# First-layer feature stage: PSUM tile layout, pool sizes and accumulation scratch reworked, with an extra PSUM pool for the later layers

A Trainium2 kernel in Tile, reviewed for correctness before it was run.

## The reference

~~~python
import numpy as np
import jax
import jax.numpy as jnp
def _softmax(x, axis=-1):
    return jax.nn.softmax(x, axis=axis)
def _gelu(x):
    return jax.nn.gelu(x, approximate=True)
def _silu(x):
    return jax.nn.silu(x)
def _sigmoid(x):
    return jax.nn.sigmoid(x)
def _layernorm(x, axis=-1, eps=1e-5):
    m = jnp.mean(x, axis=axis, keepdims=True)
    v = jnp.var(x, axis=axis, keepdims=True)
    return (x - m) / jnp.sqrt(v + eps)
def _scatter_add(tgt, idx, src, axis=0):
    return tgt.at[idx].add(src)
def _segment_sum(src, seg, n):
    return jax.ops.segment_sum(src, seg, n)
kernel_name = 'mk_adj_resnorm_d4_adj_64_a9a1d7'
def setup_inputs(seed: int = 0):
    np.random.seed(seed)
    _w = jnp.asarray
    def _rec_inputs():
        import jax
        import jax.numpy as jnp
        _gk = jax.random.key(seed)
        x = -0.0002928 + 1 * jax.random.normal(jax.random.fold_in(_gk, 1), (8, 2048, 64), jnp.float32)
        _w = (1.0 + jnp.arange(2048, dtype=jnp.float32)) ** -0.5
        _w = _w / _w.mean()
        _pij = jnp.clip(0.00195312 * _w[:, None] * _w[None, :], 0.0, 1.0)
        _a = jax.random.uniform(jax.random.fold_in(_gk, 2), (2048, 2048)) < _pij
        _a = jnp.logical_or(_a, jnp.swapaxes(_a, -1, -2))
        _a = jnp.logical_or(_a, jnp.eye(2048, dtype=bool))
        _af = _a.astype(jnp.float32)
        _af = _af / jnp.maximum(_af.sum(-1, keepdims=True), 1.0)
        adj = _af
        return x, adj
    x, adj = _rec_inputs()
    def _L0_gnn_setup():
        import jax, jax.numpy as jnp
        import numpy as np
        key = jax.random.key(seed)
        ks = jax.random.split(key, 5)
        B, N, IN, OUT, K, D = (32, 2048, 64, 64, 3, 16)
        x = jax.random.normal(ks[0], (B, N, IN), dtype=jnp.float32)
        A = jax.random.uniform(ks[1], (N, N), dtype=jnp.float32)
        A = A / jnp.sum(A, axis=-1, keepdims=True)
        embedding = jax.random.normal(ks[2], (N, D), dtype=jnp.float32) * 0.3
        weight = jax.random.normal(ks[3], (D, K, IN, OUT), dtype=jnp.float32) * 0.1
        bias = jax.random.normal(ks[4], (D, OUT), dtype=jnp.float32) * 0.1
        return {'x': x, 'A': A, 'embedding': embedding, 'weight': weight, 'bias': bias}
    _L0_gnn_all = _L0_gnn_setup()
    _L0_gnn_in = {k: v for k, v in _L0_gnn_all.items() if k in ('embedding', 'weight', 'bias', )}
    del _L0_gnn_all
    def _L1_gnn_setup():
        import jax, jax.numpy as jnp
        import numpy as np
        B, N, F, L = (4, 8192, 64, 2)
        key = jax.random.key(seed)
        k1, k2, k3 = jax.random.split(key, 3)
        x = jax.random.normal(k1, (B, N, F), dtype=jnp.float32)
        net_params = jax.random.normal(k2, (L * F * F,), dtype=jnp.float32)
        A = jax.random.normal(k3, (N, N), dtype=jnp.float32)
        return {'x': x, 't': 0, 'net_params': net_params, 'A': A}
    _L1_gnn_all = _L1_gnn_setup()
    _L1_gnn_in = {k: v for k, v in _L1_gnn_all.items() if k in ('net_params', )}
    del _L1_gnn_all
    def _L2_gnn_setup():
        import jax, jax.numpy as jnp
        import numpy as np
        B, N, F_IN, F_OUT = (65536, 17, 64, 64)
        key = jax.random.key(seed)
        k1, k2, k3, k4 = jax.random.split(key, 4)
        x = jax.random.normal(k1, (B, N, F_IN), dtype=jnp.float32)
        adj = jax.random.uniform(k2, (N, N), dtype=jnp.float32)
        adj = (adj + adj.T) * 0.5
        weight_self = jax.random.normal(k3, (F_IN, F_OUT), dtype=jnp.float32) * (1.0 / np.sqrt(F_IN))
        weight_neighbor = jax.random.normal(k4, (F_IN, F_OUT), dtype=jnp.float32) * (1.0 / np.sqrt(F_IN))
        bias = jnp.zeros((F_OUT,), dtype=jnp.float32)
        return {'x': x, 'adj': adj, 'weight_self': weight_self, 'weight_neighbor': weight_neighbor, 'bias': bias}
    _L2_gnn_all = _L2_gnn_setup()
    _L2_gnn_in = {k: v for k, v in _L2_gnn_all.items() if k in ('weight_self', 'weight_neighbor', 'bias', )}
    del _L2_gnn_all
    def _L3_gnn_setup():
        import jax, jax.numpy as jnp
        import numpy as np
        B, N, IN_SIZE, K, OUT = (32, 2048, 64, 2, 64)
        NUM_MATRICES = 2 * K + 1
        key = jax.random.key(seed)
        k1, k2, k3, k4 = jax.random.split(key, 4)
        inputs_and_state = jax.random.normal(k1, (B, N, IN_SIZE), dtype=jnp.float32)
        support0 = jax.random.uniform(k2, (N, N), dtype=jnp.float32) / N
        support1 = jax.random.uniform(k3, (N, N), dtype=jnp.float32) / N
        fan_in, fan_out = (IN_SIZE * NUM_MATRICES, OUT)
        std = 1.414 * np.sqrt(2.0 / (fan_in + fan_out))
        weight = jax.random.normal(k4, (fan_in, fan_out), dtype=jnp.float32) * std
        bias = jnp.zeros((OUT,), dtype=jnp.float32)
        return {'inputs_and_state': inputs_and_state, 'support0': support0, 'support1': support1, 'weight': weight, 'bias': bias}
    _L3_gnn_all = _L3_gnn_setup()
    _L3_gnn_in = {k: v for k, v in _L3_gnn_all.items() if k in ('weight', 'bias', )}
    del _L3_gnn_all
    return {
        "x": x,
        "adj": adj,
        "L0_gnn_embedding": _L0_gnn_in["embedding"],
        "L0_gnn_weight": _L0_gnn_in["weight"],
        "L0_gnn_bias": _L0_gnn_in["bias"],
        "L1_gnn_net_params": _L1_gnn_in["net_params"],
        "L2_gnn_weight_self": _L2_gnn_in["weight_self"],
        "L2_gnn_weight_neighbor": _L2_gnn_in["weight_neighbor"],
        "L2_gnn_bias": _L2_gnn_in["bias"],
        "L3_gnn_weight": _L3_gnn_in["weight"],
        "L3_gnn_bias": _L3_gnn_in["bias"],
    }
def reference(x, adj, L0_gnn_embedding, L0_gnn_weight, L0_gnn_bias, L1_gnn_net_params, L2_gnn_weight_self, L2_gnn_weight_neighbor, L2_gnn_bias, L3_gnn_weight, L3_gnn_bias):
    import jax
    import jax.numpy as jnp
    def _L0_gnn_ref(x, A, embedding, weight, bias):
        import jax, jax.numpy as jnp
        import numpy as np
        K = weight.shape[1]
        N = A.shape[-2]
        w = jnp.einsum('nd,dkio->nkio', embedding, weight)
        b = jnp.einsum('nd,do->no', embedding, bias)
        As = [jnp.eye(N, dtype=x.dtype)]
        if K > 1:
            As.append(A)
        for _ in range(2, K):
            As.append(2.0 * (A @ As[-1]) - As[-2])
        A_stack = jnp.stack(As, 0)
        x_g = jnp.einsum('knm,bmc->bnkc', A_stack, x)
        out = jnp.einsum('bnki,nkio->bno', x_g, w)
        return out + b
    def _L1_gnn_ref(x, t, net_params, A):
        import jax, jax.numpy as jnp
        import numpy as np
        B, N, F, L = (4, 8192, 64, 2)
        weights = net_params.reshape(L, F, F)
        z = x.reshape(-1, A.shape[1], F)
        for i in range(L):
            h = jnp.einsum('mn,bnf->bmf', A, z)
            z = jnp.einsum('bmf,fg->bmg', h, weights[i])
            z = jax.nn.relu(z)
        return z
    def _L2_gnn_ref(x, adj, weight_self, weight_neighbor, bias):
        import jax, jax.numpy as jnp
        import numpy as np
        B, N, F_IN, F_OUT = (65536, 17, 64, 64)
        out_self = jnp.einsum('bni,io->bno', x, weight_self)
        x_neighbors = jnp.einsum('nm,bmi->bni', adj, x)
        out_neighbors = jnp.einsum('bni,io->bno', x_neighbors, weight_neighbor)
        return out_self + out_neighbors + bias
    def _L3_gnn_ref(inputs_and_state, support0, support1, weight, bias):
        import jax, jax.numpy as jnp
        import numpy as np
        B, N, IN_SIZE, K, OUT = (32, 2048, 64, 2, 64)
        NUM_MATRICES = 2 * K + 1
        x0 = inputs_and_state
        x_stack = [x0]
        for support in (support0, support1):
            x1 = jnp.einsum('ij,bjk->bik', support, x0)
            x_stack.append(x1)
            x_prev, x_curr = (x0, x1)
            for _ in range(2, K + 1):
                x2 = 2.0 * jnp.einsum('ij,bjk->bik', support, x_curr) - x_prev
                x_stack.append(x2)
                x_prev, x_curr = (x_curr, x2)
        x_cat = jnp.concatenate(x_stack, axis=-1)
        out = jnp.einsum('bnf,fo->bno', x_cat, weight) + bias
        return out
    x = _layernorm(x + _L0_gnn_ref(x, adj, L0_gnn_embedding, L0_gnn_weight, L0_gnn_bias), axis=-1)
    x = _layernorm(x + _L1_gnn_ref(x, 0, L1_gnn_net_params, adj), axis=-1)
    x = _layernorm(x + _L2_gnn_ref(x, adj, L2_gnn_weight_self, L2_gnn_weight_neighbor, L2_gnn_bias), axis=-1)
    x = _layernorm(x + _L3_gnn_ref(x, adj, adj, L3_gnn_weight, L3_gnn_bias), axis=-1)
    return x
_drawn_inputs = setup_inputs
def setup_inputs(seed=0):
    import zlib
    import numpy as np
    out = dict(_drawn_inputs(seed))
    spreads = {'L2_gnn_bias': (0.0, 0.1), 'L3_gnn_bias': (0.0, 0.1)}
    factors = {}
    for name, (base, spread) in spreads.items():
        noise = np.random.default_rng([zlib.crc32(name.encode()), seed]).standard_normal(out[name].shape)
        drawn = base * np.exp(spread * noise) if base else spread * noise
        out[name] = jnp.asarray(drawn.astype(out[name].dtype))
    for name, factor in factors.items():
        out[name] = (out[name] * factor).astype(out[name].dtype)
    return out
~~~

## The kernel before

This version failed with a data race:

~~~text
PsumBankConflict: PSUM bank conflict (core 0): PE WRITE(y1_1086) and the earlier PE WRITE(y1_1086) both use PSUM bank 5, partitions 0-31, and nothing orders them: the earlier instruction is PE instruction #426 and engine PE is only synchronized with PE instructions through #412. PSUM collision: two Tensor Engine matmuls from different row tiles (stationary operands at SBUF partitions 64 and 0, tiling mode 64x128) write the same PSUM bank quadrant (partitions 0-127 and 0-127) without ordering. The PE array runs different row tiles of one tiling mode concurrently; on trn2 this is NRT error 1004 (PSUM_COLLISION) at 4 or more fp32 columns per matmul and silently wrong sums at 1-2 columns. Order the two with a semaphore wait, or put them on different banks. (neuron-cc's scheduler fences such pairs, in a pass concourse does not run; Tile serializes the accesses to each PSUM bank.)
Prior Instruction I-1088 :  PE Matmult wait:S[DMASW4_49]>=48 out=[dt.float32@y1_1086_set+256:[[512, 128], [1, 256]]] in=[dt.float32@wn_106_set+196864:[[3072, 64], [1, 256]], dt.float32@xT_1076_set+32768:[[512, 64], [1, 128]]] start_tensor_calc=True stop_tensor_calc=False tile_size=(64, 128) tile_position=(64, 0) 
Current Instruction I-1089 :  PE Matmult out=[dt.float32@y1_1086_set:[[512, 128], [1, 256]]] in=[dt.float32@wn_106_set+256:[[3072, 64], [1, 256]], dt.float32@xT_1076_set:[[512, 64], [1, 128]]] start_tensor_calc=True stop_tensor_calc=False tile_size=(64, 128) tile_position=(0, 0) 
~~~

~~~python
from contextlib import ExitStack
import concourse.bass as bass
import concourse.tile as tile
from concourse import mybir
from concourse.bass import ts
from concourse.masks import make_identity
from concourse._compat import with_exitstack
F32 = mybir.dt.float32
AF = mybir.ActivationFunctionType
ALU = mybir.AluOpType
AX = mybir.AxisListType
PSUM = bass.MemoryType.PSUM
DRAM = bass.MemoryType.DRAM
P = 128
EPS = 1e-5
GW = 512
TG = GW // P
A11, A12, A22, S1, S2, S3, S4 = range(7)
class Pump:
    def __init__(self):
        self.jobs = []
        self.rate = 1
        self.gate = None
        self.owed = 0
    def add(self, gen):
        self.jobs.append(gen)
    def mark(self):
        self.gate = self.jobs[-1] if self.jobs else None
    def pass_mark(self):
        while self.gate in self.jobs:
            self.step(1)
    def step(self, n=1):
        self.owed += n
        n, self.owed = int(self.owed), self.owed - int(self.owed)
        while n > 0 and self.jobs:
            try:
                next(self.jobs[0])
                n -= 1
            except StopIteration:
                self.jobs.pop(0)
    def drain(self):
        while self.jobs:
            self.step(1)
@with_exitstack
def kernel_body(
    ctx: ExitStack,
    tc: tile.TileContext,
    x: bass.AP,
    xT: bass.AP,
    blocks: bass.AP,
    emb: bass.AP,
    embT: bass.AP,
    w_l0: bass.AP,
    b_l0: bass.AP,
    w_l1: bass.AP,
    w_self: bass.AP,
    w_neigh: bass.AP,
    b_l2: bass.AP,
    w_l3: bass.AP,
    b_l3: bass.AP,
    out: bass.AP,
):
    nc = tc.nc
    N, BF = x.shape
    D = emb.shape[1]
    F = b_l0.shape[1]
    B = BF // F
    NT = N // P
    NG = N // GW
    NP = B // 2
    DQ = D // 4
    BLK = TG * GW
    big = ctx.enter_context(tc.tile_pool(name="big", bufs=1))
    const = ctx.enter_context(tc.tile_pool(name="const", bufs=1))
    small = ctx.enter_context(tc.tile_pool(name="small", bufs=1))
    ring = ctx.enter_context(tc.tile_pool(name="ring", bufs=4))
    ring2 = None
    sums = ctx.enter_context(tc.tile_pool(name="sums", bufs=1))
    dram = ctx.enter_context(tc.tile_pool(name="dram", bufs=1, space=DRAM))
    t1T = dram.tile([NP, P, N], F32, tag="t1T", name="t1T")
    pump = Pump()
    first = ExitStack()
    xy = big.tile([P, NT, 2, BF], F32, tag="xy", name="xy")
    x_v = x.rearrange("(t p) c -> p t c", p=P)
    out_v = out.rearrange("(t p) c -> p t c", p=P)
    comb = [dram.tile([8, P, BLK], F32, tag=f"comb{q}", name=f"comb{q}") for q in range(7)]
    def slice_chunk(ns, j):
        a = ring.tile([P, NG, TG * P], F32, tag="a", name="a")
        nc.sync.dma_start(a, blocks[:, j, :, ns].rearrange("i p m n -> p i (m n)"))
        return a
    chunks = {}
    for j in range(NG):
        chunks[0, j] = slice_chunk(0, j)
        tq = slice(j * TG, (j + 1) * TG)
        nc.scalar.dma_start(xy[:, tq, 0, :], x_v[:, tq, :])
    ident = const.tile([P, P], F32, tag="ident", name="ident")
    make_identity(nc, ident)
    W1A, W1B, W2N, W2S, W3X, W3A, W3AA = range(7)
    wd = const.tile([P, 7, P], F32, tag="wd", name="wd")
    b2 = const.tile([P, F], F32, tag="b2", name="b2")
    b3 = const.tile([P, F], F32, tag="b3", name="b3")
    def xcol(slot, t, p):
        return xy[:, t, slot, ts(p, 2 * F)]
    loads = 0
    def load(q, s):
        nonlocal loads
        loads += 1
        a = (ring if ring2 is None or loads % 3 else ring2).tile([P, TG, TG, P], F32, tag="a", name="a")
        if q in (A11, A12, A22) and s < 4:
            i, j = {A11: (0, 0), A12: (0, 2), A22: (2, 2)}[q]
            nc.sync.dma_start(a, blocks[i + s // 2, j + s % 2])
        else:
            nc.sync.dma_start(a, comb[q][s].rearrange("p (n m c) -> p n m c", n=TG, m=TG))
        return a
    def product(src, feature, between=None, rate=1):
        def quarter(h, c):
            return xy[:, h * NT // 2 : (h + 1) * NT // 2, src, c * 4 * F : (c + 1) * 4 * F]
        def add(out, a, b, op=ALU.add):
            nc.vector.tensor_tensor(out, a, b, op)
            return out
        def new_t():
            return sums.tile([P, NT // 2, 4 * F], F32, tag="T", name="T", bufs=3)
        def new_c():
            return sums.tile([P, 4, GW], F32, tag="C", name="C", bufs=4)
        def inner(q, b, finish):
            b11, b12, b21, b22 = (
                b[:, hm * TG : (hm + 1) * TG, ts(hc, 2 * F)] for hm in range(2) for hc in range(2)
            )
            def new():
                return sums.tile([P, TG, 2 * F], F32, tag="t", name="t", bufs=5)
            t1 = add(new(), b12, b11, ALU.subtract)
            t2 = add(new(), b22, t1, ALU.subtract)
            t3 = add(new(), b22, b12, ALU.subtract)
            t4 = add(new(), b21, t2, ALU.subtract)
            def mul(ps, s, xb, start, stop=True):
                a = load(q, s)
                for m in range(TG):
                    nc.tensor.matmul(
                        ps, xb[:, m, :], a[:, :, m, :], start=(start and m == 0),
                        stop=(m == TG - 1), skip_group_check=True,
                    )
                pump.step(pump.rate)
            def bank(n):
                return p_mm.tile([P, GW], F32, tag="mm", name=f"mm{n}")
            pa, pb = bank("a"), bank("b")
            mul(pa, 0, b11, True)
            p1 = sums.tile([P, GW], F32, tag="p1", name="p1")
            nc.scalar.copy(p1, pa)
            mul(pb, 5, t2, True)
            u2 = add(sums.tile([P, GW], F32, tag="u2", name="u2"), pb, p1)
            mul(pa, 1, b21, False)
            finish(0, pa, None)
            mul(pb, 6, t3, False)
            u3 = add(sums.tile([P, GW], F32, tag="u3", name="u3"), pb, p1)
            pc = bank("c")
            mul(pc, 4, t1, True)
            finish(3, pc, u3)
            mul(pb, 3, t4, False)
            finish(2, pb, p1)
            mul(pc, 7, b22, False)
            finish(1, pc, u2)
        def fresh(c):
            def finish(blk, ps, plus):
                if plus is None:
                    nc.scalar.copy(c[:, blk, :], ps)
                else:
                    add(c[:, blk, :], ps, plus)
            return finish
        def onto(c, base):
            def finish(blk, ps, plus):
                if plus is None:
                    add(c[:, blk, :], ps, base[:, blk, :])
                else:
                    tmp = sums.tile([P, GW], F32, tag="tmp", name="tmp", bufs=2)
                    add(tmp, ps, plus)
                    add(c[:, blk, :], tmp, base[:, blk, :])
            return finish
        def hand_over(c, ih, ch):
            for blk in range(4):
                pump.add(feature(2 * ih + blk // 2, 2 * ch + blk % 2, c[:, blk, :]))
        b11, b12, b21, b22 = (quarter(h, c) for h in range(2) for c in range(2))
        pump.pass_mark()
        u, v = new_c(), new_c()
        inner(A11, b11, fresh(u))
        t1 = add(new_t(), b12, b11, ALU.subtract)
        inner(S1, t1, fresh(v))
        pump.drain()
        pump.rate = rate
        if between is not None:
            between()
        t2 = add(new_t(), b22, t1, ALU.subtract)
        c = new_c()
        inner(A12, b21, onto(c, u))
        hand_over(c, 0, 0)
        inner(S2, t2, onto(u, u))
        c = new_c()
        add(c, u, v)
        inner(S4, b22, onto(c, c))
        hand_over(c, 0, 1)
        pump.mark()
        t3 = add(new_t(), b22, b12, ALU.subtract)
        add(t2, b21, t2, ALU.subtract)
        inner(S3, t3, onto(u, u))
        add(v, v, u)
        hand_over(v, 1, 1)
        inner(A22, t2, onto(u, u))
        hand_over(u, 1, 0)
    def to_nodes(dst, pool, tiles, p, hT):
        pt = pool.tile([P, TG, P], F32, tag="pt", name="pt_n")
        for k in range(TG):
            nc.tensor.transpose(pt[:, k, :], hT[:, ts(k, P)], ident)
        nc.scalar.copy(xy[:, tiles, dst, ts(p, 2 * F)], pt)
    def layernorm(i, c, slot, bias=None, store=False):
        cols = slice(c * BF // 2, (c + 1) * BF // 2)
        tiles = slice(i * TG, (i + 1) * TG)
        shape = [P, TG, B // 2, F]
        v = xy[:, tiles, slot, cols].rearrange("p t (b f) -> p t b f", f=F)
        if bias is not None:
            nc.vector.tensor_tensor(v, v, bias.to_broadcast(shape), ALU.add)
        sm = small.tile(shape[:3], F32, tag="sm", name="sm", bufs=2)
        nc.vector.tensor_reduce(sm, v, AX.X, ALU.add)
        nc.vector.scalar_tensor_tensor(
            v, sm.unsqueeze(3).to_broadcast(shape), -1.0 / F, v, ALU.mult, ALU.add
        )
        sq = small.tile(shape, F32, tag="sq", name="sq")
        nc.scalar.activation(sq, v, AF.Square)
        yield
        ss = small.tile(shape[:3], F32, tag="ss", name="ss")
        nc.vector.tensor_reduce(ss, sq, AX.X, ALU.add)
        nc.vector.tensor_scalar(ss, ss, 1.0 / F, EPS, ALU.mult, ALU.add)
        rs = small.tile(shape[:3], F32, tag="rs", name="rs")
        nc.vector.reciprocal(rs, ss)
        nc.scalar.activation(rs, rs, AF.Sqrt)
        nw = small.tile(shape[:3], F32, tag="nw", name="nw")
        nc.vector.tensor_tensor(nw, rs, rs, ALU.mult)
        nc.vector.scalar_tensor_tensor(nw, nw, -0.5, ss, ALU.mult, ALU.mult)
        nc.vector.scalar_tensor_tensor(rs, nw, 1.5, rs, ALU.add, ALU.mult)
        nc.vector.tensor_tensor(v, v, rs.unsqueeze(3).to_broadcast(shape), ALU.mult)
        if store:
            nc.sync.dma_start(out_v[:, tiles, cols], xy[:, tiles, slot, cols])
        yield
    def then(feature, finish):
        seen = set()
        def both(i, p, hT):
            yield from feature(i, p, hT)
            seen.add((i, p))
            if (i, p ^ 1) in seen:
                yield from finish(i, p // 2)
        return both
    if True:
        l0 = first.enter_context(tc.tile_pool(name="l0", bufs=1))
        e_sb = l0.tile([P, NT, D], F32, tag="e_sb", name="e_sb")
        nc.gpsimd.dma_start(e_sb, emb.rearrange("(t p) d -> p t d", p=P))
        wn = l0.tile([P, 3, D, F], F32, tag="wn", name="wn")
        def load_weights():
            for k in range(2):
                half = slice(k * F, (k + 1) * F)
                for n in range(3):
                    nc.gpsimd.dma_start(wn[half, n], w_l0[:, n].rearrange("d i o -> i d o"))
            nc.gpsimd.memset(wd, 0.0)
            w3 = l0.tile([P, 5, F], F32, tag="tT", name="w3", bufs=2)
            for k in range(2):
                half = slice(k * F, (k + 1) * F)
                for i, src in ((W1A, w_l1[0]), (W1B, w_l1[1]), (W2N, w_neigh), (W2S, w_self)):
                    nc.gpsimd.dma_start(wd[half, i, half], src)
                nc.gpsimd.dma_start(w3[half], w_l3.rearrange("(k i) o -> i k o", i=F))
            nc.gpsimd.dma_start(b2, b_l2.to_broadcast([P, F]))
            nc.gpsimd.dma_start(b3, b_l3.to_broadcast([P, F]))
            return w3
        def sum_weights(w3):
            nc.vector.tensor_tensor(wn[:, 0], wn[:, 0], wn[:, 2], ALU.subtract)
            nc.vector.tensor_scalar(wn[:, 2], wn[:, 2], 2.0, None, ALU.mult)
            for k in range(2):
                half = slice(k * F, (k + 1) * F)
                nc.vector.tensor_tensor(wd[half, W3A, half], w3[half, 1], w3[half, 3], ALU.add)
                nc.vector.tensor_tensor(w3[half, 2], w3[half, 2], w3[half, 4], ALU.add)
                nc.vector.tensor_tensor(wd[half, W3X, half], w3[half, 0], w3[half, 2], ALU.subtract)
                nc.vector.tensor_scalar(wd[half, W3AA, half], w3[half, 2], 2.0, None, ALU.mult)
        def prepare(ns, ch):
            def add(out, a, b, op=ALU.add):
                nc.vector.tensor_tensor(out, a, b, op)
            def keep(q, s0, src):
                dst = comb[q][s0 : s0 + 4].rearrange("s p (n c) -> p s n c", n=TG)
                nc.gpsimd.dma_start(dst[:, :, ns], src)
            def inner(q, q00, q01, q10, q11):
                s = sums.tile([P, 4, GW], F32, tag="C", name="si", bufs=4)
                add(s[:, 0], q10, q11)
                add(s[:, 1], s[:, 0], q00, ALU.subtract)
                add(s[:, 2], q00, q10, ALU.subtract)
                add(s[:, 3], q01, s[:, 1], ALU.subtract)
                keep(q, 4, s)
            def raw(I, J):
                return [ch[2 * J + b][:, 2 * I + a] for a in range(2) for b in range(2)]
            def outer(a, b, op):
                s = sums.tile([P, 2, 2, GW], F32, tag="T", name="so", bufs=3)
                for c in range(2):
                    add(s[:, :, c], a(c), b(c), op)
                return s
            def rq(I, J):
                return lambda c: ch[2 * J + c][:, 2 * I : 2 * I + 2]
            def sq(s):
                return lambda c: s[:, :, c]
            def put(q, s):
                flat = s.rearrange("p a b c -> p (a b) c")
                keep(q, 0, flat)
                inner(q, *(flat[:, k] for k in range(4)))
            inner(A11, *raw(0, 0))
            inner(A12, *raw(0, 1))
            inner(A22, *raw(1, 1))
            s1 = outer(rq(1, 0), rq(1, 1), ALU.add)
            put(S1, s1)
            s2 = outer(sq(s1), rq(0, 0), ALU.subtract)
            put(S2, s2)
            s4 = outer(rq(0, 1), sq(s2), ALU.subtract)
            put(S4, s4)
            s3 = outer(rq(0, 0), rq(1, 0), ALU.subtract)
            put(S3, s3)
        with tc.tile_pool(name="p_n", bufs=4, space=PSUM) as p_n, tc.tile_pool(
            name="p_tn", bufs=2, space=PSUM
        ) as p_tn, tc.tile_pool(name="p_b", bufs=1, space=PSUM) as p_b:
            bias0 = sums.tile([D, F], F32, tag="p1", name="bias0")
            nc.gpsimd.dma_start(bias0, b_l0)
            pb = p_b.tile([P, NT, F], F32, tag="pb", name="pb")
            for g in range(NG):
                eT = l0.tile([D, GW], F32, tag="xT", name="eT", bufs=2)
                nc.gpsimd.dma_start(eT, embT[:, ts(g, GW)])
                for k in range(TG):
                    nc.tensor.matmul(pb[:, g * TG + k, :], eT[:, ts(k, P)], bias0, start=True, stop=True)
            for ns in range(TG):
                tiles = slice(ns, NT, TG)
                ps = [p_n.tile([P, GW], F32, tag="mm", name="ps_n") for p in range(NP)]
                ch = [chunks.pop((ns, j)) for j in range(NG)]
                prepare(ns, ch)
                if ns == 0:
                    w3 = load_weights()
                if ns == 1:
                    sum_weights(w3)
                for j in range(NG):
                    for p in range(NP):
                        for m in range(TG):
                            nc.tensor.matmul(
                                ps[p],
                                xcol(0, TG * j + m, p),
                                ch[j][:, :, ts(m, P)],
                                start=(j == 0 and m == 0),
                                stop=(j == NG - 1 and m == TG - 1),
                            )
                        pump.step()
                    if ns == TG - 1:
                        v = xy[:, j * TG : (j + 1) * TG, 0, :].rearrange("p t (b f) -> p t b f", f=F)
                        bias = pb[:, j * TG : (j + 1) * TG, :].unsqueeze(2).to_broadcast([P, TG, B, F])
                        nc.vector.tensor_tensor(v, v, bias, ALU.add)
                for p in range(NP):
                    hT = sums.tile([P, GW], F32, tag="tmp", name="hT", bufs=2)
                    nc.scalar.copy(hT, ps[p])
                    nc.sync.dma_start(
                        t1T[p].rearrange("f (i n c) -> f i n c", i=NG, n=TG)[:, :, ns],
                        hT.rearrange("f (i c) -> f i c", i=NG),
                    )
                    def back(p=p, hT=hT, tiles=tiles):
                        to_nodes(1, p_tn, tiles, p, hT)
                        yield
                    pump.add(back())
                if ns + 1 < TG:
                    for j in range(NG):
                        chunks[ns + 1, j] = slice_chunk(ns + 1, j)
            pump.drain()
        p_mm = ctx.enter_context(tc.tile_pool(name="p_mm", bufs=3, space=PSUM))
        if True:
            p_y = first.enter_context(tc.tile_pool(name="p_y", bufs=2, space=PSUM))
            order = [
                (2 * ih + k // 2, 2 * ch + k % 2)
                for ih, ch in ((0, 0), (0, 1), (1, 1), (1, 0)) for k in range(4)
            ]
            fetched = {}
            def fetch(k):
                if k < len(order):
                    i, p = order[k]
                    fetched[i, p] = [l0.tile([P, GW], F32, tag=n, name=n, bufs=2) for n in ("xT", "tT")]
                    for tile_, src in zip(fetched[i, p], (xT, t1T)):
                        nc.sync.dma_start(tile_, src[p][:, ts(i, GW)])
            def feature0(g, p, hT):
                if (g, p) == order[0]:
                    fetch(0)
                fetch(order.index((g, p)) + 1)
                terms = fetched.pop((g, p)) + [hT]
                for k in range(TG):
                    t = g * TG + k
                    acc = xy[:, t, 0, ts(p, 2 * F)].rearrange("p (b f) -> p b f", f=F)
                    for h in range(2):
                        s = l0.tile([P, DQ, 2, F], F32, tag="s", name="s", bufs=3)
                        ys = [p_y.tile([P, 2, DQ * F], F32, tag=f"y{c}", name=f"y{c}") for c in range(2)]
                        for n in range(3):
                            for c in range(2):
                                for b in range(2):
                                    half = slice(b * F, (b + 1) * F)
                                    d0 = h * 2 * DQ + (c ^ b) * DQ
                                    nc.tensor.matmul(
                                        ys[c ^ b][:, b, :], terms[n][half, ts(k, P)],
                                        wn[half, n, d0 : d0 + DQ, :],
                                        start=(n == 0), stop=(n == 2), skip_group_check=True,
                                    )
                        for d in range(DQ):
                            d0 = h * 2 * DQ + d
                            nc.vector.scalar_tensor_tensor(
                                acc, ys[0][:, :, ts(d, F)], e_sb[:, t, d0 : d0 + 1], acc, ALU.mult, ALU.add
                            )
                            d0 += DQ
                            nc.scalar.activation(
                                s[:, d], ys[1][:, :, ts(d, F)], AF.Copy, scale=e_sb[:, t, d0 : d0 + 1]
                            )
                        nc.gpsimd.tensor_tensor(s[:, :2], s[:, :2], s[:, 2:], ALU.add)
                        if h == 0:
                            s0 = s
                    nc.gpsimd.tensor_tensor(s[:, :2], s[:, :2], s0[:, :2], ALU.add)
                    nc.gpsimd.tensor_tensor(s[:, 0], s[:, 0], s[:, 1], ALU.add)
                    nc.gpsimd.tensor_tensor(acc, acc, s[:, 0], ALU.add)
                    yield
            def finish0(i, c):
                yield from layernorm(i, c, 0)
            product(1, then(feature0, finish0), rate=2)
    late = p_t = p_z = None
    def to_late():
        nonlocal late, p_t, p_z, ring2
        first.close()
        late = ctx.enter_context(tc.tile_pool(name="late", bufs=1))
        ring2 = ctx.enter_context(tc.tile_pool(name="ring2", bufs=2))
        p_t = ctx.enter_context(tc.tile_pool(name="p_t2", bufs=2, space=PSUM))
        p_z = ctx.enter_context(tc.tile_pool(name="p_z", bufs=2, space=PSUM))
    def pair_transposed(g, p, slot):
        pt = p_t.tile([P, GW], F32, tag="pt", name="pt2")
        for k in range(TG):
            nc.tensor.transpose(pt[:, ts(k, P)], xy[:, g * TG + k, slot, ts(p, 2 * F)], ident)
        xT = late.tile([P, GW], F32, tag=f"xT{slot}", name=f"xT{slot}")
        nc.scalar.copy(xT, pt)
        return xT
    def project(terms):
        z = p_z.tile([P, TG, P], F32, tag="z", name="z")
        for k in range(TG):
            for n, (aT, w) in enumerate(terms):
                nc.tensor.matmul(
                    z[:, k, :], aT[:, ts(k, P)], wd[:, w, :],
                    start=(n == 0), stop=(n == len(terms) - 1),
                )
        return z
    def row(b):
        return b.unsqueeze(1).unsqueeze(1)
    def part(g, p, slot):
        return xy[:, g * TG : (g + 1) * TG, slot, ts(p, 2 * F)]
    def feature1a(g, p, hT):
        nc.scalar.activation(part(g, p, 1), project([(hT, W1A)]), AF.Relu)
        yield
    def feature1b(g, p, hT):
        z = project([(hT, W1B)])
        nc.vector.scalar_tensor_tensor(part(g, p, 0), z, 0.0, part(g, p, 0), ALU.max, ALU.add)
        yield
    product(0, feature1a, to_late)
    product(1, then(feature1b, lambda i, c: layernorm(i, c, 0)))
    def feature2(g, p, hT):
        z = project([(pair_transposed(g, p, 0), W2S), (hT, W2N)])
        nc.vector.tensor_tensor(part(g, p, 1), z, part(g, p, 0), ALU.add)
        yield
    product(0, then(feature2, lambda i, c: layernorm(i, c, 1, row(b2))))
    def feature3a(g, p, hT):
        to_nodes(0, p_t, slice(g * TG, (g + 1) * TG), p, hT)
        yield
    def feature3(g, p, hT):
        x0 = pair_transposed(g, p, 1)
        x1 = pair_transposed(g, p, 0)
        yield
        z = project([(x0, W3X), (x1, W3A), (hT, W3AA)])
        nc.vector.tensor_tensor(part(g, p, 1), z, part(g, p, 1), ALU.add)
        yield
    product(1, feature3a)
    product(0, then(feature3, lambda i, c: layernorm(i, c, 1, row(b3), store=True)))
    pump.drain()
def kernel(
    x, adj, L0_gnn_embedding, L0_gnn_weight, L0_gnn_bias, L1_gnn_net_params,
    L2_gnn_weight_self, L2_gnn_weight_neighbor, L2_gnn_bias, L3_gnn_weight, L3_gnn_bias,
):
    import numpy as np
    import concourse.bacc as bacc
    from concourse.bass_utils import run_bass_kernel_spmd
    x = np.asarray(x)
    B, N, F = x.shape
    cut = np.asarray(adj).reshape(4, 4, 128, 4, 4, 128)
    layout = [
        ("x", x.transpose(1, 0, 2).reshape(N, B * F)),
        ("xT", x.transpose(0, 2, 1).reshape(B // 2, 2 * F, N)),
        ("blocks", cut.transpose(0, 3, 5, 1, 4, 2)),
        ("emb", np.asarray(L0_gnn_embedding)),
        ("embT", np.asarray(L0_gnn_embedding).T),
        ("w_l0", np.asarray(L0_gnn_weight)),
        ("b_l0", np.asarray(L0_gnn_bias)),
        ("w_l1", np.asarray(L1_gnn_net_params).reshape(2, F, F)),
        ("w_self", np.asarray(L2_gnn_weight_self)),
        ("w_neigh", np.asarray(L2_gnn_weight_neighbor)),
        ("b_l2", np.asarray(L2_gnn_bias).reshape(1, F)),
        ("w_l3", np.asarray(L3_gnn_weight)),
        ("b_l3", np.asarray(L3_gnn_bias).reshape(1, F)),
    ]
    nc = bacc.Bacc("TRN2", target_bir_lowering=False, num_devices=1)
    arrays, args = {}, []
    for name, a in layout:
        a = np.ascontiguousarray(a)
        arrays[f"in_{name}"] = a
        args.append(
            nc.dram_tensor(f"in_{name}", a.shape, mybir.dt.from_np(a.dtype), kind="ExternalInput").ap()
        )
    args.append(nc.dram_tensor("out", (N, B * F), F32, kind="ExternalOutput").ap())
    with tile.TileContext(nc) as tc:
        kernel_body(tc, *args)
    r = run_bass_kernel_spmd(nc, [arrays], core_ids=[0])
    o = np.asarray(r.results[0]["out"])
    return np.ascontiguousarray(o.reshape(N, B, F).transpose(1, 0, 2))
~~~

## The change

The rewrite gives each half of the embedding dimension one PSUM tile `y` of two full banks. The two 64-row stationary halves then always write different banks, which removes the collision seen before. Half 0 is reduced on VectorE straight into `acc`; half 1 is scaled on ScalarE into `s` and folded by a GpSimd tree. PSUM is shared out again: two banks for the products and six for `y` during the first layer, and a third product bank from `p_mm2` once the first layer's pools close. A finer yield with `rate=4` keeps the pumped work interleaved with the products.

~~~diff
--- before.py
+++ after.py
@@ -67,9 +67,9 @@
     B = BF // F
     NT = N // P
     NG = N // GW
     NP = B // 2
-    DQ = D // 4
+    DH = D // 2
     BLK = TG * GW
     big = ctx.enter_context(tc.tile_pool(name="big", bufs=1))
     const = ctx.enter_context(tc.tile_pool(name="const", bufs=1))
     small = ctx.enter_context(tc.tile_pool(name="small", bufs=1))
@@ -101,8 +101,10 @@
     b3 = const.tile([P, F], F32, tag="b3", name="b3")
     def xcol(slot, t, p):
         return xy[:, t, slot, ts(p, 2 * F)]
     loads = 0
+    banks = 0
+    p_mm2 = None
     def load(q, s):
         nonlocal loads
         loads += 1
         a = (ring if ring2 is None or loads % 3 else ring2).tile([P, TG, TG, P], F32, tag="a", name="a")
@@ -140,9 +142,12 @@
                         stop=(m == TG - 1), skip_group_check=True,
                     )
                 pump.step(pump.rate)
             def bank(n):
-                return p_mm.tile([P, GW], F32, tag="mm", name=f"mm{n}")
+                nonlocal banks
+                banks += 1
+                pool = p_mm if p_mm2 is None or banks % 3 else p_mm2
+                return pool.tile([P, GW], F32, tag="mm", name=f"mm{n}")
             pa, pb = bank("a"), bank("b")
             mul(pa, 0, b11, True)
             p1 = sums.tile([P, GW], F32, tag="p1", name="p1")
             nc.scalar.copy(p1, pa)
@@ -364,11 +369,11 @@
                 if ns + 1 < TG:
                     for j in range(NG):
                         chunks[ns + 1, j] = slice_chunk(ns + 1, j)
             pump.drain()
-        p_mm = ctx.enter_context(tc.tile_pool(name="p_mm", bufs=3, space=PSUM))
+        p_mm = ctx.enter_context(tc.tile_pool(name="p_mm", bufs=2, space=PSUM))
         if True:
-            p_y = first.enter_context(tc.tile_pool(name="p_y", bufs=2, space=PSUM))
+            p_y = first.enter_context(tc.tile_pool(name="p_y", bufs=3, space=PSUM))
             order = [
                 (2 * ih + k // 2, 2 * ch + k % 2)
                 for ih, ch in ((0, 0), (0, 1), (1, 1), (1, 0)) for k in range(4)
             ]
@@ -386,46 +391,45 @@
                 terms = fetched.pop((g, p)) + [hT]
                 for k in range(TG):
                     t = g * TG + k
                     acc = xy[:, t, 0, ts(p, 2 * F)].rearrange("p (b f) -> p b f", f=F)
+                    s = l0.tile([P, DH, 2, F], F32, tag="s", name="s", bufs=2)
                     for h in range(2):
-                        s = l0.tile([P, DQ, 2, F], F32, tag="s", name="s", bufs=3)
-                        ys = [p_y.tile([P, 2, DQ * F], F32, tag=f"y{c}", name=f"y{c}") for c in range(2)]
+                        y = p_y.tile([P, 2, DH * F], F32, tag="y", name="y")
                         for n in range(3):
-                            for c in range(2):
-                                for b in range(2):
-                                    half = slice(b * F, (b + 1) * F)
-                                    d0 = h * 2 * DQ + (c ^ b) * DQ
-                                    nc.tensor.matmul(
-                                        ys[c ^ b][:, b, :], terms[n][half, ts(k, P)],
-                                        wn[half, n, d0 : d0 + DQ, :],
-                                        start=(n == 0), stop=(n == 2), skip_group_check=True,
-                                    )
-                        for d in range(DQ):
-                            d0 = h * 2 * DQ + d
-                            nc.vector.scalar_tensor_tensor(
-                                acc, ys[0][:, :, ts(d, F)], e_sb[:, t, d0 : d0 + 1], acc, ALU.mult, ALU.add
-                            )
-                            d0 += DQ
-                            nc.scalar.activation(
-                                s[:, d], ys[1][:, :, ts(d, F)], AF.Copy, scale=e_sb[:, t, d0 : d0 + 1]
-                            )
-                        nc.gpsimd.tensor_tensor(s[:, :2], s[:, :2], s[:, 2:], ALU.add)
+                            for b in range(2):
+                                half = slice(b * F, (b + 1) * F)
+                                nc.tensor.matmul(
+                                    y[:, b, :], terms[n][half, ts(k, P)],
+                                    wn[half, n, h * DH : (h + 1) * DH, :],
+                                    start=(n == 0), stop=(n == 2),
+                                )
+                        for d in range(DH):
+                            e = e_sb[:, t, h * DH + d : h * DH + d + 1]
+                            if h == 0:
+                                nc.vector.scalar_tensor_tensor(
+                                    acc, y[:, :, ts(d, F)], e, acc, ALU.mult, ALU.add
+                                )
+                            else:
+                                nc.scalar.activation(s[:, d], y[:, :, ts(d, F)], AF.Copy, scale=e)
                         if h == 0:
-                            s0 = s
-                    nc.gpsimd.tensor_tensor(s[:, :2], s[:, :2], s0[:, :2], ALU.add)
-                    nc.gpsimd.tensor_tensor(s[:, 0], s[:, 0], s[:, 1], ALU.add)
+                            yield
+                    n = DH // 2
+                    while n:
+                        nc.gpsimd.tensor_tensor(s[:, :n], s[:, :n], s[:, n : 2 * n], ALU.add)
+                        n //= 2
                     nc.gpsimd.tensor_tensor(acc, acc, s[:, 0], ALU.add)
                     yield
             def finish0(i, c):
                 yield from layernorm(i, c, 0)
-            product(1, then(feature0, finish0), rate=2)
+            product(1, then(feature0, finish0), rate=4)
     late = p_t = p_z = None
     def to_late():
-        nonlocal late, p_t, p_z, ring2
+        nonlocal late, p_t, p_z, p_mm2, ring2
         first.close()
         late = ctx.enter_context(tc.tile_pool(name="late", bufs=1))
         ring2 = ctx.enter_context(tc.tile_pool(name="ring2", bufs=2))
+        p_mm2 = ctx.enter_context(tc.tile_pool(name="p_mm2", bufs=1, space=PSUM))
         p_t = ctx.enter_context(tc.tile_pool(name="p_t2", bufs=2, space=PSUM))
         p_z = ctx.enter_context(tc.tile_pool(name="p_z", bufs=2, space=PSUM))
     def pair_transposed(g, p, slot):
         pt = p_t.tile([P, GW], F32, tag="pt", name="pt2")
~~~

## The check

The check is the build for the chip, then a run in the instruction-level simulator with its race detector on. The run must end, and the outputs must be finite and agree with the reference within bounds. The ways it can end:

A. it passes
B. a data race: two accesses to the same memory (SBUF, PSUM or DRAM) that nothing orders, a PSUM bank conflict among them
C. a semaphore race: a wait that different increments can meet, or an increment or clear that is not ordered with a wait and can change what the wait sees
D. deadlock or hang: instructions wait on each other for ever, whether the build finds the cycle, the simulator stops, or the run times out
E. NaN or inf turns up in an output or on the way
F. wrong values: finite, but they differ from the reference by more than the check allows
G. a read of memory that was never written or still holds another tile's data, or an access out of bounds
H. the build refuses the kernel: no space, an operand or instruction that the hardware rules do not allow, or a check of the builder such as low-precision accumulation
I. the chip stops the program with an error

## The review, before the run

**PSUM bank conflict, the earlier fault.** `y` is `[P, 2, DH * F]` with `DH * F` = 512 fp32, so `y[:, 0, :]` and `y[:, 1, :]` are one whole bank each. `b` selects both the row half of the stationary operand and the bank. A bank of the `p_y` pool is therefore only ever written by one row tile, on slot reuse too. Between two uses of a slot stand its VectorE or ScalarE readers. Safe.

**Accumulation groups.** The groups for `b=0` and `b=1` interleave, but in different banks. A `start` on one cannot clear the other's written bits, so dropping `skip_group_check` is sound.

**PSUM count.**
- First layer: `p_mm` 2 + `p_y` 3×2 = 8 of 8 banks.
- Later: 2 + `p_mm2` 1 + `p_t` 2 + `p_z` 2 = 7.
- Preparation, unchanged: 4 + 2 + 2 = 8.

**Slot waits in `inner` with two banks.**
- `pc` is first written after `finish(0, pa, None)`, which frees `pa`.
- The next `pa` follows `finish(2, pb, p1)`, and the next `pb` follows `finish(1, pc, u2)`.
- Every wait points back in program order, so there is no cycle.
- The first product takes 21 banks and the two inners before `to_late` take 6. Later counts divisible by 3 are therefore always `pc`, and one `p_mm2` slot is enough.

**Pump.** `feature0` now has eight yields per block instead of four, and the rate doubles with it. `pump.drain()` still runs before `between()` closes `first`, so no `feature0` outlives `l0` or `p_y`.

**Values.** VectorE takes d 0–7 and ScalarE takes d 8–15. The tree with n = 4, 2, 1 folds eight slices into `s[:, 0]`, and all eight are written first. The order of updates to `acc` follows its tracked accesses. The `fetch` order matches the four `hand_over` calls.

**SBUF space, the least trusted place.** `s` was `[P, 4, 2, 64]` (2 KiB) with `bufs=3`, 6 KiB in all. It is now `[P, DH, 2, F]` (4 KiB) with `bufs=2`, 8 KiB. Bytes per partition of everything open together with `l0`:

| Pool | Contents | Bytes |
|---|---|---|
| big | `xy` 16·2·512·4 | 65536 |
| const | 512 + 3584 + 256 + 256 | 4608 |
| small | `sq` 4096, `sm` 2·64, `ss`, `rs`, `nw` 3·64 | 4416 |
| ring | 4·8192 | 32768 |
| sums | T 24576, C 32768, t 10240, p1/u2/u3 6144, tmp 4096 | 77824 |
| l0 | `e_sb` 1024, `wn` 12288, xT 4096, tT 4096, s 8192 | 29696 |

The sum is 214848 B, or 209.8 KiB. The Trainium skill's page "SBUF — State Buffer" gives 224 KiB active less a 16 KiB descriptor scratch, about 208 KiB (212992 B) usable. The new version is over by 1856 B. The earlier version came to 212800 B and fitted with 192 B to spare, which agrees with its reaching the simulator.

Nothing is given back in the diff. Shared tags (`eT` in xT, `w3` in tT, `bias0` in p1) are already counted once. The `late` and `ring2` pools (20 KiB) open only after `first.close()`, so they are no relief and no problem. `dram` takes no SBUF.

The pools coexist by construction. `big`, `const`, `small`, `ring` and `sums` live in `ctx` for the whole kernel, and `l0` is stacked above them. The remaining doubt is whether the builder's limit is exactly 208 KiB. If it were 2 KiB more, the kernel would build, and nothing else found here would stop it.

Chances: A 0.12, B 0.03, C 0.01, D 0.02, E 0.01, F 0.02, G 0.01, H 0.77, I 0.01

Forecast: H

## The result

The version was refused by the build.

~~~text
ValueError: Not enough space for pool "l0" with 29 kb per partition, max_allocated=0 in MemoryType.SB. There was 27.03125 kb per partition left
  Pool allocated at kernel.py:256
  line 516, in kernel: kernel_body(tc, *args)
~~~

## The repair

A later version passed the same check. Against the failing version:

~~~diff
--- before.py
+++ after.py
@@ -154,29 +154,28 @@
             mul(pb, 5, t2, True)
             u2 = add(sums.tile([P, GW], F32, tag="u2", name="u2"), pb, p1)
             mul(pa, 1, b21, False)
-            finish(0, pa, None)
+            finish(0, pa, None, None)
             mul(pb, 6, t3, False)
             u3 = add(sums.tile([P, GW], F32, tag="u3", name="u3"), pb, p1)
             pc = bank("c")
             mul(pc, 4, t1, True)
-            finish(3, pc, u3)
+            finish(3, pc, u3, u3)
             mul(pb, 3, t4, False)
-            finish(2, pb, p1)
+            finish(2, pb, p1, u3)
             mul(pc, 7, b22, False)
-            finish(1, pc, u2)
+            finish(1, pc, u2, u2)
         def fresh(c):
-            def finish(blk, ps, plus):
+            def finish(blk, ps, plus, tmp):
                 if plus is None:
                     nc.scalar.copy(c[:, blk, :], ps)
                 else:
                     add(c[:, blk, :], ps, plus)
             return finish
         def onto(c, base):
-            def finish(blk, ps, plus):
+            def finish(blk, ps, plus, tmp):
                 if plus is None:
                     add(c[:, blk, :], ps, base[:, blk, :])
                 else:
-                    tmp = sums.tile([P, GW], F32, tag="tmp", name="tmp", bufs=2)
                     add(tmp, ps, plus)
                     add(c[:, blk, :], tmp, base[:, blk, :])
             return finish
@@ -356,7 +355,7 @@
                         bias = pb[:, j * TG : (j + 1) * TG, :].unsqueeze(2).to_broadcast([P, TG, B, F])
                         nc.vector.tensor_tensor(v, v, bias, ALU.add)
                 for p in range(NP):
-                    hT = sums.tile([P, GW], F32, tag="tmp", name="hT", bufs=2)
+                    hT = sums.tile([P, GW], F32, tag=f"u{2 + p % 2}", name="hT")
                     nc.scalar.copy(hT, ps[p])
                     nc.sync.dma_start(
                         t1T[p].rearrange("f (i n c) -> f i n c", i=NG, n=TG)[:, :, ns],
~~~

## Which parts matter

Each of these was run through the same check:

- only the part of the repair at lines 359 to 359 (from `hT = sums.tile([P, GW], F32, tag="tmp", name="hT", bufs=2)`) of the failing version: was refused by the build, as before
- the repair without its part at lines 179 to 179 (from `tmp = sums.tile([P, GW], F32, tag="tmp", name="tmp", bufs=2)`) of the failing version: was refused by the build, as before
- the repair without its part at lines 359 to 359 (from `hT = sums.tile([P, GW], F32, tag="tmp", name="hT", bufs=2)`) of the failing version: was refused by the build, as before

## Why

The line that causes it is the new scratch tile in `feature0`: `s = l0.tile([P, DH, 2, F], F32, tag="s", name="s", bufs=2)`. With `DH = D // 2` = 8, one `s` is 8·2·64·4 = 4096 B per partition, and two slots take 8192 B. The version before had `s = l0.tile([P, DQ, 2, F], ..., bufs=3)` with `DQ` = 4, which is 2048 B times three, or 6144 B. Fewer slots hid the doubled size, and the pool `l0` grew by 2048 B.

The whole of `l0` is now as follows.
- `e_sb`: 16·16·4 = 1024 B.
- `wn`: 3·16·64·4 = 12288 B.
- Tag `xT`: 2·2048 B, which `eT` shares.
- Tag `tT`: 2·2048 B, which `w3` shares.
- Tag `s`: 8192 B.

The sum is 29696 B, exactly the "29 kb per partition" of the message. The message leaves 27.03125 kb, which is 27680 B, so the pool is 2016 B too large. The old `l0` of 27648 B would have fitted with 32 B to spare, and the earlier version did get past the build and failed in the simulator.

The space is short because `big`, `const`, `small`, `ring` and `sums` are entered on `ctx` and stay open under `l0`. Of these, `sums` is the largest, at 77824 B. It holds `tmp` at two slots of 2048 B. Two places use that tag: the scratch in `onto` and `hT` in the preparation stage. The pools `late` and `ring2` play no part, because they open only after `first.close()`.

The repair does not touch `l0`. It removes the tag `tmp` from `sums`, which frees 4096 B. By the message's figure, 31776 B would then be left for a pool of 29696 B.

Two edits do this together:
- In `onto`, the line `tmp = sums.tile(...)` is deleted, and `finish` takes a scratch tile from its caller. The callers pass a sum that is at or past its last use. `finish(3, pc, u3, u3)` overwrites `u3` as it consumes it, `finish(2, pb, p1, u3)` uses it again afterwards, and `finish(1, pc, u2, u2)` does the same with `u2`.
- `hT` moves to `tag=f"u{2 + p % 2}"`. It still alternates between two slots of 2048 B, now slots that `sums` holds anyway.

The runs of parts decide that both are needed. With only the `hT` line changed, the build still refuses. With the `tmp` line kept, it refuses. With the `hT` line kept on `tmp`, it refuses. In each case the tag survives with two slots, and nothing is freed.

The extra parameter in the two `finish` definitions and the four calls only carries the scratch tile. These lines were not run apart. This is a cure and not a silencing: the kernel needs less SBUF, and the same check passed. The PSUM layout, PSUM pools and pump rate of the change had no part in the refusal: the message names a pool in `MemoryType.SB`, and the repair leaves them as they are.

The evidence does not settle every byte. Adding up the tiles printed in the code gives 185152 B for the five other pools. With the 27680 B left, that implies a limit or other users 160 B away from 208 KiB, and what those bytes are is not shown. Whether `bufs=1` on `s` would also have built is not run.

## On a chip

No program exists to run, since the build stops first, so the fault cannot do silent harm on a chip. The limit is a real one: the Trainium skill's page "SBUF — State Buffer" gives about 208 KiB usable per partition once the DMA-descriptor scratch is taken out of 224 KiB, and the tiles counted from the code exceed that.

## The review in hindsight

The forecast was right, and the step that decided it was the full table of open pools. It counted `s` as slots times size, 6 KiB before and 8 KiB after, and found "The new version is over by 1856 B". Its `l0` row of 29696 B is exactly the tool's 29 kb. Noting that "Nothing is given back in the diff" closed the way out.

Two figures were slightly off. The review says the earlier version "fitted with 192 B to spare", but the message's 27.03125 kb puts that at 32 B, and the overrun at 2016 B instead of 1856 B. The review took the limit as exactly 208 KiB with no other users, and it named the exact limit as its remaining doubt. The difference of 160 B is not explained by the tiles printed in the code or by the page, and it did not change the answer.

## What to carry to other kernels

When a change alters a tile's shape and its `bufs` together, multiply the two: fewer slots of a larger tile can cost more space. Then add up every pool that is open at the same time, because a kernel with few bytes to spare can be refused for growth in any one of them. To free all the slots of a shared tag, move every user of that tag off it. Here both users of `tmp` asked for the same size and the same two slots, and in the runs of parts the build still refused while either one stayed on the tag.
